# A change to a kernel

A Trainium2 kernel in raw Bass. Each change is traced through the code before it is run; then its result is given, and at the end why.

## The inputs

From the reference program:

~~~python
kernel_name = 'mk_audio_tower_d1_tok_audfeat256_r4_925321'
~~~

The reference program's inputs, by name, type and shape:

~~~text
x: float32 [128, 64, 750]
L0_tok_w: float32 [1, 64]
L0_tok_b: float32 [1]
L0_attn_w_qkv: float32 [192, 64]
L0_attn_b_qkv: float32 [192]
L0_attn_w_proj: float32 [64, 64]
L0_attn_b_proj: float32 [64]
L0_attn_scale: float32 []
L0_attn_riem_scale: float32 []
L0_attn_grassman_scale: float32 []
L0_attn_bn_gamma: float32 [24]
L0_attn_bn_beta: float32 [24]
L0_attn_bn_mean: float32 [24]
L0_attn_bn_var: float32 [24]
L0_attn_conv_w: float32 [8, 24]
L0_attn_conv_b: float32 [8]
L0_ffn_route_id: int32 [64]
L0_ffn_Wi: float32 [128, 64]
L0_ffn_bi: float32 [128]
L0_ffn_Wr: float32 [2, 16, 128, 128]
L0_ffn_br: float32 [2, 16, 128]
L0_ffn_Ws: float32 [2, 1, 128, 128]
L0_ffn_bs: float32 [2, 1, 128]
L0_ffn_Wo: float32 [64, 128]
L0_ffn_bo: float32 [64]
~~~

## The kernel

This version passes the check below. Parts that the changes do not touch are left out, as marked.

~~~python
from contextlib import ExitStack
import numpy as np
import concourse.bass as bass
import concourse.mybir as mybir
F32 = mybir.dt.float32
BF16 = mybir.dt.bfloat16
I32 = mybir.dt.int32
ALU = mybir.AluOpType
ACT = mybir.ActivationFunctionType
AX = mybir.AxisListType
B, C, T = 128, 64, 750
WIN = 8
N = (T + WIN - 1) // WIN
NP = 96
TP = N * WIN
H, D = 8, 8
PAIRS = B // 2
NT, NTAU = 6, 12
HID, EXP, LAYERS = 128, 16, 2
GP = 16
NG = PAIRS // GP
CP = 4
NCH = PAIRS // CP
HALF = TP // 2
LN_EPS = 1e-5
# ... lines 26 to 39 stand in the diff
        pool_step = ctx.enter_context(sem("pool_step"))
        dve_step = ctx.enter_context(sem("dve_step"))
# ... lines 42 to 47 stand in the diff
        key_order = ctx.enter_context(nc.sbuf_tensor("key_order", [128, 128], F32))
        head_order = ctx.enter_context(nc.sbuf_tensor("head_order", [128, 128], F32))
        row_sel = ctx.enter_context(nc.sbuf_tensor("row_sel", [128, 2, 32], F32))
        bn_rows = ctx.enter_context(nc.sbuf_tensor("bn_rows", [128, 4, 24], F32))
        dot_sum = ctx.enter_context(nc.sbuf_tensor("dot_sum", [128, 1], F32))
        w_in = ctx.enter_context(nc.sbuf_tensor("w_in", [128, 4, 64], F32))
        wi_in = ctx.enter_context(nc.sbuf_tensor("wi_in", [128, 64], F32))
        wo_in = ctx.enter_context(nc.sbuf_tensor("wo_in", [64, 128], F32))
        bias_in = ctx.enter_context(nc.sbuf_tensor("bias_in", [35, 128], F32))
        cols = k["cols"]
        tokw, conv2, conv_rows = cols[:, 5:6], cols[:, 24:32], cols[:, 32:56]
# ... lines 59 to 64 stand in the diff
        @block.sync
        def _(sp):
            def load(dst, src):
                sp.dma_start(dst, src).then_inc(param_in, 16)
# ... lines 69 to 71 left out
            load(k["bias_row"][:].rearrange("n b f -> n (b f)"), raw(p["rows"], 0, [[0, NP], [1, 2 * 3 * C]]))
            load(bn_rows[:].rearrange("p n f -> p (n f)"), raw(p["rows"], 2 * 3 * C, [[0, 128], [1, 4 * 3 * H]]))
# ... lines 74 to 82 left out
        def _(pool):
            done = 0
            def step(ins):
                nonlocal done
                done += 1
                ins.then_inc(pool_step, 1)
                pool.wait_ge(pool_step, done)
# ... lines 90 to 105 left out
            for b in range(2):
                q = slice(64 * b, 64 * b + 64)
# ... lines 108 to 110 left out
                                    pattern=[[-8, 16]], channel_multiplier=1))
            step(pool.affine_select(out=m, in_=m, compare_op=ALU.is_ge, fill=0.0, base=7,
                                    pattern=[[8, 16]], channel_multiplier=-1))
            diagonal(k["delta_q"][:], 0, [[-8, 16], [-1, 8]], 1)
# ... lines 115 to 126 stand in the diff
            def step(ins):
                nonlocal done
                done += 1
                ins.then_inc(dve_step, 1)
                dve.wait_ge(dve_step, done)
            step(dve.memset(x_g[:, :, :, T:TP], 0.0))
            dve.wait_ge(param_in, 16 * n_loads)
            dve.wait_ge(pool_step, marks["score_w"])
            step(dve.tensor_scalar(k["score_w"][:], k["score_w"][:], tokw, None, ALU.mult))
            marks["x"] = done
            step(dve.tensor_scalar(bn_rows[:, 3, :], bn_rows[:, 3, :], BN_EPS, None, ALU.add))
            step(dve.tensor_scalar(bn_col[:, :, 1], bn_col[:, :, 1], BN_EPS, None, ALU.add))
# ... lines 139 to 148 left out
            step(dve.tensor_tensor(k["conv_const"], k["conv_const"], dot_sum[:], ALU.add))
            step(dve.tensor_scalar(k["conv1"], k["conv1"], bn_col[:, 0, 0:1], cols[:, 6:7], ALU.mult, ALU.mult))
            step(dve.tensor_scalar(conv2, conv2, bn_col[:, 1, 0:1], cols[:, 7:8], ALU.mult, ALU.mult))
            dve.wait_ge(pool_step, marks["zeroed"])
            dve.wait_ge(pe_step, 1)
# ... lines 154 to 157 left out
            dve.wait_ge(pe_step, 2)
            for b in range(2):
                q = slice(64 * b, 64 * b + 64)
                for s in range(3):
                    step(dve.tensor_copy(k["w_tok"][q, b, 64 * s:64 * s + 64], k["w_bd"][q, s, q]))
                step(dve.tensor_copy(k["wi_bd"][q, b, :], ps_t[q, 1, 0:128]))
            step(dve.tensor_copy(k["wo_t"][:], ps_t[:, 1, 128:192]))
            step(dve.tensor_copy(k["ffn_bias"][:, 0:35], ps_t[:, 1, 192:227]))
            step(dve.tensor_copy(route_f[:, 0, :], k["route_in"][:, :]))
            step(dve.tensor_scalar(route_f[:, 1, :], route_f[:, 0, :], 0.0, None, ALU.is_ge))
            step(dve.tensor_scalar(route_f[:, 2, :], route_f[:, 0, :], float(EXP), None, ALU.is_lt))
            step(dve.tensor_tensor(route_f[:, 1, :], route_f[:, 1, :], route_f[:, 2, :], ALU.mult))
            step(dve.tensor_scalar(route_f[:, 3, :], route_f[:, 0, :], 0.0, float(EXP), ALU.max, ALU.min))
# ... lines 171 to 181 stand in the diff
            for n in range(2):
                q = slice(64 * n, 64 * n + 64)
                step(dve.tensor_copy(head_order[:, q].rearrange("p (x o) -> p x o", o=8),
                                     k["ident"][:, q].rearrange("p (o x) -> p x o", o=8)))
            step(dve.tensor_reduce(k["mask4"][:], k["mask16"][:].rearrange("p (j g) -> p g j", g=4), AX.X, ALU.add))
            step(dve.tensor_tensor(mix_rows[:].rearrange("p (m o) -> p m o", o=8),
                                   conv2.unsqueeze(1).broadcast_to([128, 4, 8]),
                                   delta4[:].unsqueeze(2).broadcast_to([128, 4, 8]), ALU.mult))
            marks["mix_rows"] = done
            dve.wait_ge(pe_step, 3)
            step(dve.tensor_copy(k["mix_w"][:], ps_t[:, 1, 256:288]))
            step(dve.tensor_copy(k["head_const"][:], ps_t[:, 1, 288:289]))
            step(dve.scalar_tensor_tensor(out=k["pad_bias"][:], in0=k["mask16"][:, 15:16], scalar=-PAD_GAP, in1=k["head_const"][:],
                                          op0=ALU.mult, op1=ALU.add))
        @block.scalar
        def _(act):
            load_quarter(act, p["x"], x_g, x_in, 0, 0, 0)
            act.wait_ge(dve_step, marks["bn"])
            act.activation(bn_rows[:, 3, :], bn_rows[:, 3, :], ACT.Sqrt).then_inc(act_step, 1)
            act.activation(bn_col[:, :, 1], bn_col[:, :, 1], ACT.Sqrt).then_inc(act_step, 1)
            act.wait_ge(pool_step, marks["pool"])
# ... lines 203 to 208 stand in the diff
            pe.wait_ge(pool_step, marks["score_w"])
            for s in range(4):
                mm = pe.transpose(ps_t[0:64, 0, s * 128:s * 128 + 128], w_in[:, s, :], k["ident"][:])
            mm = pe.transpose(ps_t[0:64, 1, 0:128], wi_in[:, :], k["ident"][:])
            for s in range(4):
                mm = pe.matmul(ps_t[64:128, 0, s * 128:s * 128 + 128], w_in[:, s, :], k["ident"][:], start=True, stop=True)
            mm.then_inc(pe_step, 1)
            pe.matmul(ps_t[64:128, 1, 0:128], wi_in[:, :], k["ident"][:], start=True, stop=True)
# ... lines 217 to 227 stand in the diff
def load_quarter(eng, x, x_g, x_in, g, a, q):
    rows = x.rearrange("b f t -> (b f) t").rearrange("(n p) t -> p n t", p=128)
# ... lines 230 to 241 stand in the diff
        stored = [ctx.enter_context(sem(f"stored{a}")) for a in range(2)]
        drained = [ctx.enter_context(sem(f"drained{h}")) for h in range(2)]
        def sb(name, shape, dt=F32):
# ... lines 245 to 255 stand in the diff
        std = sb("j_std", [NP, 2 * CP])
        rstd = sb("j_rstd", [NP, 2, 2 * CP])
        tok = sb("tok", [NP, 2, CP, 2, 192])
        own = sb("own", [128, 2 * CP, 4, D])
        ps_spread = ctx.enter_context(nc.psum_tensor("ps_spread", [128, 4, 512], F32))
        ps_c = bank("ps_c")
        ps_tok = ctx.enter_context(nc.psum_tensor("ps_tok", [NP, 2, 512], F32))
        block = ctx.enter_context(nc.Block())
# ... lines 264 to 269 stand in the diff
            c, odd = divmod(i - begun, 2)
            return c if not odd and 0 <= c < NCH else None
        @block.sync
        def _(sp):
            def load(m):
# ... lines 275 to 277 left out
                load_quarter(sp, x, x_g, x_in, g, g % 2, q)
            def store(c):
                a, batches = c % 2, slice(2 * CP * c, 2 * CP * (c + 1))
                for h in range(2):
                    sp.wait_ge(drained[h], c + 1)
                rows = tok[:, a].rearrange("p r b f -> p (r b) f")
                sp.dma_start(v_dram[batches].rearrange("b j f -> j b f"), rows[:, :, 128:192]).then_inc(stored[a], 16)
                sp.dma_start(qk_dram[batches].rearrange("b j f -> j b f"), rows[:, :, 0:128]).then_inc(stored[a], 16)
                sp.dma_start(top_dram[batches].rearrange("b m f -> m b f"), rows[0:D, :, 0:128]).then_inc(stored[a], 16)
            def kept_rows(g):
                for a in range(2):
                    sp.wait_ge(stored[a], 96 * (g + 1))
                sp.dma_start(qk_rows[0:NP, g], qk_dram[span(g, 2 * GP)].rearrange("b j f -> j b f")).then_inc(rows_in[g], 16)
# ... lines 291 to 300 left out
        @block.tensor
        def _(pe):
            def score(g, n):
                mm = score_pair(pe, x_g, x_in, ps_score, k, g % 2, n, g // 2)
# ... lines 305 to 323 stand in the diff
                if c:
                    pe.wait_ge(s["std_done"], c)
                    pe.wait_ge(s["gram_out"], c)
                pe.matmul(ps_c[:, 0:W], k["cent_w"][:], tokens[:, span(c, CP), :].rearrange("p r m -> p (r m)"),
# ... lines 328 to 333 left out
            def rows(c, h):
# ... lines 335 to 344 left out
            def grams(c):
# ... lines 346 to 348 left out
                for r in range(CP):
                    for b in range(2):
                        for j in range(4):
                            part = tok[0:N, c % 2, r, b, 32 * j:32 * j + 32]
# ... lines 353 to 359 stand in the diff
                c = chunk_at(i, 4)
                if c is not None:
                    variance(c)
                    rows(c, 0)
# ... lines 364 to 374 left out
        def parted(eng, g, part):
            a = g % 2
            if part == "hi":
                eng.wait_ge(s["weights_done"], g + 1)
                eng.activation(parts[0:64, a, 0, :], flat, ACT.Copy).then_inc(s["hi_done"], 1)
            if part == "rest":
                eng.wait_ge(s["hi_done"], g + 1)
                eng.tensor_tensor(rest[:], flat, parts[0:64, a, 0, :], ALU.subtract).then_inc(s["rest_done"], 1)
            if part == "mid":
                eng.wait_ge(s["rest_done"], g + 1)
                eng.activation(mid[:], rest[:], ACT.Copy).then_inc(s["mid_done"], 1)
                eng.wait_ge(s["mid_done"], g + 1)
                eng.activation(parts[64:128, a, 0, :], mid[:], ACT.Copy).then_inc(s["mid_moved"], 1)
            if part == "lo":
                eng.wait_ge(s["mid_done"], g + 1)
                eng.tensor_tensor(parts[0:64, a, 1, :], rest[:], mid[:], ALU.subtract).then_inc(s["lo_done"], 1)
        @block.scalar
        def _(act):
            def softmax(g, part):
                if part == 0:
                    if g:
                        act.wait_ge(s["scores_done"], g)
                    for quarter in range(4):
                        rows = slice(32 * quarter, 32 * quarter + 32)
                        half, at = divmod(quarter, 2)
                        out = act.activation(flat[32 * half:32 * half + 32, at * (TP // 4):(at + 1) * (TP // 4)], ps_score[rows, 0:TP // 4],
                                             ACT.Identity, bias=k["tok_bias"][rows])
                    out.then_inc(s["scores_out"], 1)
                if part == 1:
                    act.wait_ge(s["shifted"], g + 1)
                    act.activation(soft[:], soft[:], ACT.Exp).then_inc(s["exps"], 1)
                if part == 2:
                    parted(act, g, "hi")
                if part == 3:
                    parted(act, g, "mid")
            def odd_weights(i):
# ... lines 411 to 413 left out
                act.activation(halves(w_odd[:, i % 2, :]), ps_spread[:, 2:4, 0:HALF], ACT.Copy).then_inc(s["odd_out"], 1)
            def squares(c):
# ... lines 416 to 420 left out
                act.activation(xc[:].rearrange("p r m -> p (r m)"), ps_c[:, 0:W], ACT.Copy).then_inc(s["kept"], 1)
            def deviation(c):
                act.wait_ge(s["var_done"], c + 1)
                if c:
                    act.wait_ge(s["rstd_done"], c)
                act.activation(std[:], ps_c[0:NP, W:W + 2 * CP], ACT.Sqrt, bias=k["ln_eps"][0:NP, 0:1]).then_inc(s["std_done"], 1)
            def grams_out(c):
                act.wait_ge(s["gram_done"], c + 1)
# ... lines 429 to 436 stand in the diff
                    grams_out(c)
                c = chunk_at(i, 4)
                if c is not None:
                    deviation(c)
                if i < STEPS:
                    odd_weights(i)
                c = chunk_at(i, 3)
                if c is not None:
                    squares(c)
# ... lines 446 to 451 stand in the diff
                pool.wait_ge(s["gram_out"], c + 1)
                pool.tensor_tensor(own[:], own[:], k["mask4"][:].unsqueeze(1).unsqueeze(3).broadcast_to([128, 2 * CP, 4, D]), ALU.mult).then_inc(s["gram_owned"], 1)
                pool.wait_ge(s["gram_owned"], c + 1)
# ... lines 455 to 463 stand in the diff
                    pool.wait_ge(s["odd_out"], i + 1)
                    pool.tensor_tensor(odd, odd, w_odd[:, i % 2, :], ALU.mult).then_inc(s["odd_done"], 1)
                c = chunk_at(i, 5)
                if c is not None:
                    gram_sum(c)
                if i < STEPS - HP and i % HP == 5:
# ... lines 470 to 475 stand in the diff
                def over(view):
                    return view.unsqueeze(2).broadcast_to([64, N // 2, WIN])
                if part == 0:
                    dve.wait_ge(s["scores_out"], g + 1)
                    dve.tensor_reduce(stat[:, 0, :], soft[:], AX.X, ALU.max).then_inc(s["maxima"], 1)
                    dve.wait_ge(s["maxima"], g + 1)
                    dve.tensor_tensor(soft[:], soft[:], over(stat[:, 0, :]), ALU.subtract).then_inc(s["shifted"], 1)
                if part == 1:
                    dve.wait_ge(s["exps"], g + 1)
                    dve.tensor_reduce(stat[:, 1, :], soft[:], AX.X, ALU.add).then_inc(s["sums_done"], 1)
                    dve.wait_ge(s["sums_done"], g + 1)
                    dve.reciprocal(stat[:, 2, :], stat[:, 1, :]).then_inc(s["inv_done"], 1)
                    dve.wait_ge(s["inv_done"], g + 1)
                    dve.tensor_tensor(soft[:], soft[:], over(stat[:, 2, :]), ALU.mult).then_inc(s["weights_done"], 1)
            def product(i):
                even = x_g[:, (i // HP) % 2, 2 * (i % HP), :]
                dve.wait_ge(s["spread_done"], 2 * i + 1)
                dve.tensor_tensor(halves(even), halves(even), ps_spread[:, 0:2, 0:HALF], ALU.mult).then_inc(s["even_done"], 1)
            def pooled(i, odd):
                dve.wait_ge(s["odd_done" if odd else "even_done"], i + 1)
                dve.tensor_reduce(tokens[:, 2 * i + odd, 0:N], x_g[:, (i // HP) % 2, 2 * (i % HP) + odd, :].rearrange("p (w k) -> p w k", k=WIN),
                                  AX.X, ALU.add).then_inc(s["odd_pooled" if odd else "even_pooled"], 1)
            def pads(c):
                dve.wait_ge(s["odd_pooled"], 2 * c + 2)
                dve.wait_ge(s["even_pooled"], 2 * c + 2)
                dve.tensor_reduce(tokens[:, span(c, CP), N:NP], tokens[:, span(c, CP), N - 2:N].unsqueeze(3), AX.X, ALU.max).then_inc(s["ready"], 1)
            def inverse(c):
# ... lines 503 to 506 left out
                dve.reciprocal(rstd[:, c % 2], std[:]).then_inc(s["rstd_done"], 1)
            def rows_out(c, h):
# ... lines 509 to 514 left out
                for e in range(2):
                    for b in range(2):
                        r = 2 * h + e
                        out = dve.scalar_tensor_tensor(out=tok[:, a, r, b, :], in0=ps_tok[:, b, 192 * e:192 * e + 192],
# ... lines 519 to 526 stand in the diff
                c = chunk_at(i, 4)
                if c is not None:
                    inverse(c)
                    rows_out(c, 0)
# ... lines 531 to 535 left out
                if i < STEPS:
                    pooled(i, 0)
                c = chunk_at(i, 4)
                if c is not None:
# ... lines 540 to 545 stand in the diff
    last = max(lag for lag, _ in stages)
    def edge(c):
        for lag, part in stages:
            if 0 <= c - lag < count:
                part(c - lag, (c - lag) % 2)
# ... lines 551 to 553 left out
    with eng.Fori(peeled // 2, count // 2) as twice:
        for parity in range(2):
            for lag, part in stages:
# ... lines 557 to 561 left out
def orthogonalise(nc, p, gram, m_t, top_dram, qk_dram, qk_rows, rows_in, q_cm, k_cm, k):
    sem = nc.semaphore
    KH = 2 * H
    with ExitStack() as ctx:
        top_in = ctx.enter_context(sem("top_in"))
        aug_zero = ctx.enter_context(sem("aug_zero"))
        turned = ctx.enter_context(sem("turned"))
        top_turned = ctx.enter_context(sem("top_turned"))
        dve_step = ctx.enter_context(sem("dve_step"))
        roots = ctx.enter_context(sem("roots"))
        m_turned = ctx.enter_context(sem("m_turned"))
        experts_in = [ctx.enter_context(sem(f"experts_in{l}")) for l in range(LAYERS)]
        qk_done = ctx.enter_context(sem("qk_done"))
        qk_out = ctx.enter_context(sem("qk_out"))
        experts_done = ctx.enter_context(sem("experts_done"))
        experts_out = ctx.enter_context(sem("experts_out"))
# ... lines 578 to 580 left out
        rows = ctx.enter_context(nc.sbuf_tensor("head_rows", [128, KH, D, D], F32))
# ... lines 582 to 594 left out
        marks = {}
        @block.sync
        def _(sp):
            sp.dma_start(top[:].rearrange("p n k d -> p (n k d)"), top_dram.rearrange("b m f -> b (m f)")).then_inc(top_in, 16)
# ... lines 599 to 601 left out
            for g in range(2, NG):
                sp.wait_ge(qk_done, 2 * (g - 1) * (GP // CP))
                sp.dma_start(qk_rows[0:NP, g % 2], qk_dram[span(g, 2 * GP)].rearrange("b j f -> j b f")).then_inc(rows_in[g], 16)
# ... lines 605 to 610 left out
        def _(act):
            def queries_keys(c, a):
                for s, out in enumerate((q_cm, k_cm)):
# ... lines 614 to 619 left out
                    act.activation(dst, src, ACT.Copy).then_inc(qk_out, 1)
            act.wait_ge(top_in, 16)
            act.activation(aug[:, :, :, 2 * D:3 * D], top[:].rearrange("p n k d -> p k d n"), ACT.Copy).then_inc(top_turned, 1)
            for l in range(LAYERS):
                act.activation(k["ffn_w"][:, EXP, l, HID:HID + 1], k["ffn_bias"][:, 32 + l:33 + l], ACT.Copy)
                act.activation(k["ffn_w"][:, 0:EXP, l, HID], k["ffn_bias"][:, 16 * l:16 * l + 16], ACT.Identity,
                               bias=k["ffn_bias"][:, 32 + l:33 + l])
            for c in range(NCH // 2):
                queries_keys(c, c % 2)
            for n, (l, lo, hi) in enumerate(EXPERT_BANKS):
                if n == ROOTS_AT:
                    act.wait_ge(dve_step, DIAG_STEP)
                    act.activation(rs[:], diag[:], ACT.Sqrt).then_inc(roots, 1)
                act.wait_ge(experts_done, n + 1)
                act.activation(k["ffn_w"][:, lo:hi, l, 0:HID], ps_turn[:, 4 + n % 4, 0:HID * (hi - lo)].rearrange("p (e f) -> p e f", f=HID),
                               ACT.Copy).then_inc(experts_out, 1)
# ... lines 636 to 638 left out
        def _(dve):
            done = 0
            def count(ins):
                nonlocal done
                done += 1
                ins.then_inc(dve_step, 1)
            def step(ins):
                count(ins)
                dve.wait_ge(dve_step, done)
# ... lines 648 to 655 left out
            for j in range(D - 1):
# ... lines 657 to 665 left out
                for place, product in places:
                    dve.wait_ge(dve_step, done - 1)
                    count(dve.tensor_tensor(aug[:, :, j + 1:D, place], aug[:, :, j + 1:D, place], product[:, :, 0:left, :], ALU.subtract))
                dve.wait_ge(dve_step, done - 1)
            dve.wait_ge(dve_step, done)
# ... lines 671 to 711 left out
        def _(pe):
# ... lines 713 to 716 left out
            def queries_keys(c, a):
                pe.wait_ge(rows_in[c * CP // GP], 16)
# ... lines 719 to 749 left out
            pe.wait_ge(dve_step, marks["m"])
# ... lines 751 to 760 left out
def attend(nc, q_cm, k_cm, m_t, o_cm, v_dram, h, spare, out, k):
    sem = nc.semaphore
    SLOTS = 4
    with ExitStack() as ctx:
        names = ("m_ready keys_ready turned_ready mix_ready v_ready kt_done dots_done squared keyed mixed "
                 "max_done max_turned max_heads max_ready max_spread shift_done sub_done exp_done half_done sums_done av_done inv_done out_done")
        s = {n: ctx.enter_context(sem(n)) for n in names.split()}
        v_in = [ctx.enter_context(sem(f"v_in{a}")) for a in range(2)]
        q_in = [ctx.enter_context(sem(f"q_in{a}")) for a in range(2)]
        def sb(name, shape):
            return ctx.enter_context(nc.sbuf_tensor(name, shape, F32))
# ... lines 772 to 783 left out
        half = sb("half", [128, 2, 3, N])
# ... lines 785 to 793 left out
        f = {n: ctx.enter_context(sem("f_" + n)) for n in f_names.split()}
        stored = [ctx.enter_context(sem(f"out_stored{a}")) for a in range(2)]
# ... lines 796 to 800 left out
        rows = sb("rows", [N, 2, CP, 2 * C])
# ... lines 802 to 806 left out
        def flat(view):
# ... lines 808 to 826 left out
        def _(sp):
            def load(i, a):
# ... lines 829 to 833 left out
                for b in range(2):
                    src = v_dram[span(2 * i + b, 1)].rearrange("b (x t) f -> x (b t f)", t=NT)
                    sp.dma_start(v_rep[:, a, b, :], src.unsqueeze(1).broadcast_to([16, H, NT * C])).then_inc(v_in[a], 16)
            for i in range(PAIRS):
                load(i, i % 2)
            def store(c, a):
                sp.wait_ge(f["row_out"], c + 1)
                sp.dma_start(out[span(c, 2 * CP)].rearrange("b n f -> n b f"),
                             rows[:, a].rearrange("n r (b f) -> n (r b) f", b=2)).then_inc(stored[a], 16)
# ... lines 843 to 846 left out
        def _(pool):
# ... lines 848 to 856 left out
            def turning(i, a):
                if later(i, 2):
                    pool.wait_ge(s["kt_done"], i - 1)
                pool.tensor_tensor(m_blk[:, a], m_t[:, span(i, 1), :].broadcast_to([128, 16, D]),
                                   k["mask16"][:].unsqueeze(2).broadcast_to([128, 16, D]), ALU.mult).then_inc(s["m_ready"], 1)
            def halves(j, a):
                pool.wait_ge(s["exp_done"], 2 * j + 2)
                if later(j, 1):
                    pool.wait_ge(s["sums_done"], 2 * j)
                pool.tensor_tensor(half[:], prob[:, a, :, 0:3, :], prob[:, a, :, 3:6, :], ALU.add).then_inc(s["half_done"], 1)
# ... lines 867 to 902 left out
        def _(pe):
# ... lines 904 to 911 left out
            def dots(i, a, g):
# ... lines 913 to 918 left out
                for c in range(SLOTS):
                    for v in range(2):
                        for b in range(2):
                            rows = slice(64 * b, 64 * b + 64)
# ... lines 923 to 945 left out
            def denominators(j):
                pe.wait_ge(s["sums_done"], 2 * j + 2)
# ... lines 948 to 978 left out
            def step(i, a):
                dots(i, a, 0)
                if i + 2 < PAIRS:
                    turn_keys(i + 2, a)
                if i >= 1:
                    turn_max(i - 1)
                dots(i, a, 1)
                if i >= 1:
                    spread_max(i - 1)
                if i >= 2:
                    attended(i - 2, a)
                    denominators(i - 2)
                dots(i, a, 2)
                linear(i, a)
                mixing(i)
# ... lines 994 to 1016 left out
            def spread_squares(c, a):
                pe.wait_ge(f["squared"], c + 1)
                pe.matmul(bank_of(STAT_BANK)[:, 0:W], k["mean_w"][:], flat(f_sq[:, a]), start=True, stop=True).then_inc(f["var_done"], 1)
# ... lines 1020 to 1050 left out
            def turn(c, a):
# ... lines 1052 to 1068 left out
        def _(act):
            def exps(prev, a, v):
                act.wait_ge(s["sub_done"], 3 * prev + 2 * v + 1)
                if v == 0:
                    act.activation(prob[:, a, :, 0:3], prob[:, a, :, 0:3], ACT.Exp, bias=k["head_const"][:]).then_inc(s["exp_done"], 1)
                else:
                    act.activation(prob[:, a, :, 3], prob[:, a, :, 3], ACT.Exp, bias=k["head_const"][:])
                    act.activation(prob[:, a, :, 4:6], prob[:, a, :, 4:6], ACT.Exp, bias=k["pad_bias"][:]).then_inc(s["exp_done"], 1)
# ... lines 1077 to 1081 left out
            def step(i, a, has_prev, has_prev2, has_next2):
                if has_prev:
                    act.wait_ge(s["mixed"], 2 * i)
                squares(i, 0)
                squares(i, 1)
                if has_prev:
                    exps(i - 1, 1 - a, 0)
                squares(i, 2)
                if has_prev:
                    exps(i - 1, 1 - a, 1)
# ... lines 1092 to 1103 left out
            def root_of(c, a):
# ... lines 1105 to 1107 left out
                act.activation(std[:, a], rows_of(STAT_BANK), ACT.Sqrt, bias=k["ln_eps"][:, 0:1]).then_inc(f["std_done"], 1)
            def hidden_out(c, a):
                if later(c, 1):
                    act.wait_ge(f["lay_done"], 2 * CP * c)
                for b in range(2):
                    act.wait_ge(f["hid_done"], 2 * c + b + 1)
                    act.activation(flat(hid[:, 0, b]), bank_of(HID_BANKS[b])[:, 0:W], ACT.Relu, bias=k["ffn_bias"][:, 34:35]).then_inc(f["hid_out"], 1)
            def relus(c, a, l):
                if l and later(c, 1):
                    act.wait_ge(f["wo_done"], c)
                for r in (range(CP) if l == 0 else (0, 2)):
                    act.wait_ge(f["lay_done"], 2 * CP * c + CP * l + r + 1)
                    act.activation(hid[:, l + 1, :, r, :], pair_of(r).rearrange("p (b n) -> p b n", b=2), ACT.Relu,
                                   bias=w_sel[:, a, r, l, HID:HID + 1]).then_inc(f["act_out"], 1)
            def rows_out(c, a):
# ... lines 1123 to 1125 left out
                act.activation(rows[:, a].rearrange("p r f -> p (r f)"), bank_of(OUT_BANK)[0:N, :], ACT.Copy).then_inc(f["row_out"], 1)
# ... lines 1127 to 1133 left out
        def _(dve):
            def maxima(prev):
                for b in range(2):
                    dve.wait_ge(s["mixed"], 2 * prev + b + 1)
                    dve.tensor_reduce(top[:, b, :], bass.AP(ps_a[:].tensor, 1024 * b, [[4 * 512, 128], [1, N], [512, 2], [N, 3]]),
                                      AX.XY, ALU.max).then_inc(s["max_done"], 1)
            def key_blocks(i, a):
# ... lines 1141 to 1143 left out
                dve.tensor_tensor(k_blk[:, a, :, 1], ps_m[:, KT_AT:KT_AT + NP].rearrange("p (u m) -> p u m", m=4).unsqueeze(2).broadcast_to([128, NT * SLOTS, H, 4]),
                                  k["hmask"][:].unsqueeze(1).unsqueeze(3).broadcast_to([128, NT * SLOTS, H, 4]), ALU.mult).then_inc(s["turned_ready"], 1)
            def heads_max(prev):
                dve.wait_ge(s["max_turned"], prev + 1)
                dve.tensor_reduce(top_o[:], bass.AP(ps_a[:].tensor, REST, [[4 * 512, N], [1024, 2], [1, H], [H, 16]]), AX.X, ALU.max).then_inc(s["max_heads"], 1)
                dve.wait_ge(s["max_heads"], prev + 1)
                dve.tensor_reduce(top_e[:], top_o[:].unsqueeze(2).unsqueeze(4).broadcast_to([N, 2, 16, H, 1]), AX.X, ALU.max).then_inc(s["max_ready"], 1)
            def shifted(prev, a):
                dve.wait_ge(s["max_spread"], prev + 1)
                dve.tensor_scalar(shift[:], bass.AP(ps_a[:].tensor, 512 + REST, [[4 * 512, 128], [1024, 2], [1, N]]), k["head_const"][:], None, ALU.add).then_inc(s["shift_done"], 1)
# ... lines 1154 to 1156 left out
                dve.tensor_tensor(prob[:, a, :, 0:3], bass.AP(ps_a[:].tensor, 512 * BANK[0][0], [[4 * 512, 128], [512, 2], [N, 3], [1, N]]),
                                  shift[:].unsqueeze(2).broadcast_to([128, 2, 3, N]), ALU.subtract).then_inc(s["sub_done"], 1)
                for b in range(2):
                    dve.tensor_tensor(prob[:, a, b, 3:6], ps_a[:, BANK[b][1], 0:3 * N].rearrange("p (t n) -> p t n", t=3),
                                      shift[:, b, :].unsqueeze(1).broadcast_to([128, 3, N]), ALU.subtract).then_inc(s["sub_done"], 1)
            def summed(j, b):
# ... lines 1163 to 1165 left out
                dve.tensor_reduce(sums[:, b], half[:, b].rearrange("p t n -> p n t"), AX.X, ALU.add).then_inc(s["sums_done"], 1)
            def output(j):
                dve.wait_ge(s["av_done"], j + 1)
                dve.reciprocal(inv[:], ps_m[:, DEN_AT:DEN_AT + N]).then_inc(s["inv_done"], 1)
                dve.wait_ge(s["inv_done"], j + 1)
                dve.tensor_tensor(o_cm[:, span(j, 1), 0:N].rearrange("p i n -> p (i n)"), ps_m[:, AV_AT:AV_AT + N], inv[:], ALU.mult).then_inc(s["out_done"], 1)
            def step(i, a, has_prev, has_prev2, has_next2):
                if has_prev:
                    maxima(i - 1)
                if has_prev2:
                    summed(i - 2, 0)
                if has_prev:
                    heads_max(i - 1)
                if has_prev2:
                    summed(i - 2, 1)
                if has_prev:
                    shifted(i - 1, 1 - a)
                if has_prev2:
                    output(i - 2)
                if has_next2:
                    key_blocks(i + 2, a)
# ... lines 1187 to 1189 left out
            def residual(c, a):
# ... lines 1191 to 1193 left out
                dve.scalar_tensor_tensor(out=final[:], in0=rows_of(OUT_BANK), scalar=k["out_bias"],
                                         in1=chunk(h, c), op0=ALU.add, op1=ALU.add).then_inc(f["summed"], 1)
            def add(c, a):
                if not is_first(c):
                    add_to(c, a)
            def add_to(c, a):
                dve.wait_ge(f["proj_done"], c + 1)
                dve.scalar_tensor_tensor(out=chunk(h, c), in0=rows_of(STAT_BANK), scalar=k["proj_bias"],
                                         in1=chunk(h, c), op0=ALU.add, op1=ALU.add).then_inc(f["added"], 1)
            def normed(c, a):
                dve.wait_ge(f["std_done"], c + 1)
                dve.reciprocal(std[:, a], std[:, a]).then_inc(f["rstd_done"], 1)
# ... lines 1206 to 1208 left out
                dve.tensor_tensor(xn[:, a], rows_of(CENT_BANKS[a]), std[:, a], ALU.mult).then_inc(f["xn_done"], 1)
            def relus(c, a):
                if later(c, 1):
                    dve.wait_ge(f["wo_done"], c)
                for r in (1, 3):
                    dve.wait_ge(f["lay_done"], 2 * CP * c + CP + r + 1)
                    dve.tensor_scalar(hid[:, 2, :, r, :], pair_of(r).rearrange("p (b n) -> p b n", b=2),
                                      w_sel[:, a, r, 1, HID:HID + 1], 0.0, ALU.add, ALU.max).then_inc(f["dve_out"], 1)
# ... lines 1217 to 1227 left out
def audio_layer(nc, p, out, debug=None):
    with ExitStack() as ctx:
        def sb(name, shape, dt=F32):
            return ctx.enter_context(nc.sbuf_tensor(name, shape, dt))
# ... lines 1232 to 1245 left out
        tokens = sb("tokens", [128, PAIRS, NP])
        gram = sb("gram", [128, B, D])
        qk_rows = sb("qk_rows", [128, 2, 2 * GP, 2 * C])
        rows_in = [ctx.enter_context(nc.semaphore(f"rows_in{g}")) for g in range(NG)]
        v_dram = nc.dram_tensor("v_rows", (B, NP, C), F32).ap()
        qk_dram = nc.dram_tensor("qk_rows_kept", (B, NP, 2 * C), F32).ap()
        top_dram = nc.dram_tensor("top_rows", (B, D, 2 * C), F32).ap()
        with ExitStack() as first:
# ... lines 1254 to 1263 stand in the diff
            orthogonalise(nc, p, gram, m_t, top_dram, qk_dram, qk_rows, rows_in, q_cm, k_cm, k)
            attend(nc, q_cm, k_cm, m_t, q_cm, v_dram, tokens, qk_rows, out, k)
def laid_out(given):
    g = {name.replace("L0_", "").replace("attn_", "").replace("ffn_", ""): np.asarray(a) for name, a in given.items()}
# ... lines 1268 to 1289 left out
    rows = [np.tile(g["b_qkv"], 2), g["bn_gamma"], g["bn_beta"], g["bn_mean"], g["bn_var"]]
# ... lines 1291 to 1311 left out
~~~

## The check

Each version is built for the chip and then run in the instruction-level simulator with its race detector on. The run must end, and the outputs must be finite and agree with the reference within bounds. A version can fail by a data race, a semaphore race, a deadlock, NaN or inf, wrong values, a read of memory that it has not written, or a refusal by the build. The simulator fills memory that was never written with NaN and refuses most reads of bytes that still belong to an earlier tile. The race detector takes semaphore waits and drains, with what follows from them, as order. Queue order serves between TensorE's matmuls and transposes, except in the row-tile case below; on another engine it does not order a compute instruction's write after an earlier compute instruction's read, whatever the distance. It also counts as data races, when nothing orders them, two engines on one PSUM bank and 32-partition quadrant, reads included; two matmuls from different row tiles of one tiling mode into one bank and quadrant; and two Pool instructions in which different Q7 cores both read or both write the same 16 partitions, the cores being counted from each operand's start partition. A wait on an engine's compute instruction covers its earlier compute instructions. Most reads of SBUF or PSUM bytes last written under another tensor's name are refused, padding included.

## Change 1, to the kernel above

~~~diff
--- before.py
+++ after.py
@@ -26,14 +26,14 @@
 BN_EPS = 1e-5
 def raw(ap, offset, pattern):
     return bass.AP(ap.tensor, offset, pattern)
-def score_pair(pe, x_g, x_in, ps_score, k, a, n, turn):
+def score_pair(pe, x_g, x_in, ps_score, k, a, n, turn, pairs=GP):
     if n % 4 == 0:
         pe.wait_ge(x_in[a][n // 4], 16 * (turn + 1))
     for quarter in range(4):
         mm = pe.matmul(ps_score[32 * quarter:32 * quarter + 32, 0:TP // 4], k["score_w"][:, n, :],
-                       x_g[:, a, n, quarter * (TP // 4):(quarter + 1) * (TP // 4)], start=(n == 0), stop=(n == GP - 1))
+                       x_g[:, a, n, quarter * (TP // 4):(quarter + 1) * (TP // 4)], start=(n == 0), stop=(n == pairs - 1))
     return mm
-def constants(nc, p, x_g, x_in, ps_score, k):
+def constants(nc, p, x_g, x_in, ps_score, weights, k):
     sem = nc.semaphore
     with ExitStack() as ctx:
         param_in = ctx.enter_context(sem("param_in"))
@@ -42,6 +42,11 @@
         act_step = ctx.enter_context(sem("act_step"))
         pe_step = ctx.enter_context(sem("pe_step"))
         heads_done = ctx.enter_context(sem("heads_done"))
+        first_names = ("first_scored", "first_out", "first_exps", "first_hi", "first_rest", "first_mid")
+        first_scored, first_out, first_exps, first_hi, first_rest, first_mid = (ctx.enter_context(sem(n)) for n in first_names)
+        first_stat = ctx.enter_context(nc.sbuf_tensor("first_stat", [64, 3, N // 2], F32))
+        soft, rest, mid, parts = weights
+        flat = soft[:].rearrange("p w k -> p (w k)")
         ones = ctx.enter_context(nc.sbuf_tensor("ones", [128, 1], F32))
         mix_rows = ctx.enter_context(nc.sbuf_tensor("mix_rows", [128, 32], F32))
         delta4 = ctx.enter_context(nc.sbuf_tensor("delta4", [128, 4], F32))
@@ -59,6 +64,7 @@
         bn_col = cols[:, 8:12].rearrange("p (n v) -> p n v", n=2)
         route_f = ctx.enter_context(nc.sbuf_tensor("route_f", [1, 5, PAIRS], F32))
         ps_t = ctx.enter_context(nc.psum_tensor("ps_t", [128, 2, 512], F32))
+        ps_first = ctx.enter_context(nc.psum_tensor("ps_first", [128, 512], F32))
         block = ctx.enter_context(nc.Block())
         LOADS = []
         marks = {}
@@ -115,12 +121,17 @@
             for quarter in range(4):
                 diagonal(row_sel[32 * quarter:32 * quarter + 32, quarter % 2, :], 0, [[-1, 32]], 1)
             marks["pool"] = done
+            step(pool.memset(parts[64:128, :, 1, :], 0.0))
             pool.wait_ge(heads_done, 1)
             for t in range(NT):
                 step(pool.tensor_copy(k["vmask"][:, t, :], k["delta"][:]))
             step(pool.tensor_tensor(k["den_w"][:].rearrange("p (o d) -> p o d", o=8),
                                     k["delta"][:].unsqueeze(2).broadcast_to([128, 8, 8]),
                                     ones[:].unsqueeze(2).broadcast_to([128, 8, 8]), ALU.mult))
+            pool.wait_ge(first_hi, 1)
+            pool.tensor_tensor(rest[:], flat, parts[0:64, 1, 0, :], ALU.subtract).then_inc(first_rest, 1)
+            pool.wait_ge(first_mid, 1)
+            pool.tensor_tensor(parts[0:64, 1, 1, :], rest[:], mid[:], ALU.subtract)
         @block.vector
         def _(dve):
             done = 0
@@ -171,11 +182,22 @@
             step(dve.tensor_scalar(route_f[:, 3, :], route_f[:, 3, :], -float(EXP), None, ALU.add))
             step(dve.tensor_tensor(route_f[:, 3, :], route_f[:, 3, :], route_f[:, 1, :], ALU.mult))
             step(dve.tensor_scalar(k["route"][:, :], route_f[:, 3, :], float(EXP), None, ALU.add))
+            def over(view):
+                return view.unsqueeze(2).broadcast_to([64, N // 2, WIN])
+            dve.wait_ge(first_out, 1)
+            step(dve.tensor_reduce(first_stat[:, 0, :], soft[:], AX.X, ALU.max))
+            step(dve.tensor_tensor(soft[:], soft[:], over(first_stat[:, 0, :]), ALU.subtract))
+            marks["first_shifted"] = done
             dve.wait_ge(pool_step, marks["pool"])
             step(dve.tensor_reduce(k["delta"][:], k["delta_q"][:].rearrange("p q m -> p m q"), AX.X, ALU.add))
             step(dve.tensor_tensor(k["hmask"][:], k["mask16"][:, 0:8], k["mask16"][:, 8:16], ALU.add))
             dve.sem_inc(heads_done, 1)
             step(dve.tensor_tensor(k["cent_w"][:], k["ident"][:], k["mean_w"][:], ALU.subtract))
+            dve.wait_ge(first_exps, 1)
+            step(dve.tensor_reduce(first_stat[:, 1, :], soft[:], AX.X, ALU.add))
+            step(dve.reciprocal(first_stat[:, 2, :], first_stat[:, 1, :]))
+            step(dve.tensor_tensor(soft[:], soft[:], over(first_stat[:, 2, :]), ALU.mult))
+            marks["first_weights"] = done
             step(dve.tensor_tensor(delta4[:], k["delta"][:, 0:4], k["delta"][:, 4:8], ALU.add))
             step(dve.tensor_copy(key_order[:].rearrange("p (v h m) -> p v h m", v=2, m=4),
                                  k["ident"][:].rearrange("p (h v m) -> p v h m", v=2, m=4)))
@@ -203,6 +225,21 @@
             for half in range(2):
                 act.activation(k["pair_sel"][:, half].rearrange("p n (b c) -> p (n b) c", b=2),
                                row_sel[:, half, :].unsqueeze(2).broadcast_to([128, 32, C]), ACT.Copy)
+            act.wait_ge(first_scored, 1)
+            for quarter in range(4):
+                rows = slice(32 * quarter, 32 * quarter + 32)
+                half, at = divmod(quarter, 2)
+                out = act.activation(flat[32 * half:32 * half + 32, at * (TP // 4):(at + 1) * (TP // 4)], ps_first[rows, 0:TP // 4],
+                                     ACT.Identity, bias=k["tok_bias"][rows])
+            out.then_inc(first_out, 1)
+            act.wait_ge(dve_step, marks["first_shifted"])
+            act.activation(soft[:], soft[:], ACT.Exp).then_inc(first_exps, 1)
+            act.wait_ge(dve_step, marks["first_weights"])
+            act.activation(parts[0:64, 1, 0, :], flat, ACT.Copy).then_inc(first_hi, 1)
+            act.wait_ge(first_rest, 1)
+            act.activation(mid[:], rest[:], ACT.Copy).then_inc(first_mid, 1)
+            act.wait_ge(first_mid, 1)
+            act.activation(parts[64:128, 1, 0, :], mid[:], ACT.Copy)
         @block.tensor
         def _(pe):
             pe.wait_ge(param_in, 16 * n_loads)
@@ -217,11 +254,15 @@
             pe.transpose(ps_t[:, 1, 128:192], wo_in[:, :], k["ident"][0:64, 0:64])
             pe.transpose(ps_t[:, 1, 192:227], bias_in[0:35, :], k["ident"][0:35, 0:35]).then_inc(pe_step, 1)
             pe.wait_ge(dve_step, marks["x"])
+            for n in range(GP // 2):
+                mm = score_pair(pe, x_g, x_in, ps_first, k, 0, n, 0, GP // 2)
+            mm.then_inc(first_scored, 1)
             for n in range(GP):
+                if n == 3 * GP // 4:
+                    pe.wait_ge(dve_step, marks["mix_rows"])
+                    pe.matmul(ps_t[:, 1, 256:288], key_order[:], mix_rows[:], start=True, stop=True)
+                    pe.matmul(ps_t[:, 1, 288:289], head_order[:], k["conv_const"], start=True, stop=True).then_inc(pe_step, 1)
                 score_pair(pe, x_g, x_in, ps_score, k, 0, n, 0)
-            pe.wait_ge(dve_step, marks["mix_rows"])
-            pe.matmul(ps_t[:, 1, 256:288], key_order[:], mix_rows[:], start=True, stop=True)
-            pe.matmul(ps_t[:, 1, 288:289], head_order[:], k["conv_const"], start=True, stop=True).then_inc(pe_step, 1)
 GROUP_LOADS = GP // 4
 AHEAD_STEPS = 10
 PAD_GAP = 1e30
@@ -230,12 +271,12 @@
     at = g * GP + 4 * q
     eng.dma_start(x_g[:, a, 4 * q:4 * q + 4, 0:T],
                   rows[:, slice(at, at + 4) if isinstance(g, int) else bass.ds(at, 4), :]).then_inc(x_in[a][q], 16)
-def pool_project(nc, x, x_g, x_in, ps_score, tokens, gram, v_dram, qk_dram, top_dram, qk_rows, rows_in, k):
+def pool_project(nc, x, x_g, x_in, ps_score, weights, tokens, gram, v_dram, qk_dram, top_dram, qk_rows, rows_in, k):
     sem = nc.semaphore
     HP = GP // 2
     STEPS = PAIRS // 2
     with ExitStack() as ctx:
-        names = ("lo_zero scores_done scores_out maxima shifted exps sums_done inv_done weights_done hi_done rest_done "
+        names = ("scores_done scores_out maxima shifted exps sums_done inv_done weights_done hi_done rest_done "
                  "mid_done mid_moved lo_done spread_done even_done even_pooled odd_out odd_done odd_pooled "
                  "ready cent_done squared kept var_done std_done rstd_done tok_done gram_done gram_out gram_owned gram_halved gram_summed")
         s = {n: ctx.enter_context(sem("p_" + n)) for n in names.split()}
@@ -245,11 +286,8 @@
             return ctx.enter_context(nc.sbuf_tensor(name, shape, dt))
         def bank(name, rows=128):
             return ctx.enter_context(nc.psum_tensor(name, [rows, 512], F32))
-        soft = sb("soft", [64, N // 2, WIN])
-        rest = sb("rest", [64, HALF])
-        mid = sb("mid", [64, HALF], BF16)
+        soft, rest, mid, parts = weights
         stat = sb("stat", [64, 3, N // 2])
-        parts = sb("parts", [128, 2, 2, HALF], BF16)
         w_odd = sb("w_odd", [128, 2, TP])
         sq = sb("j_sq", [128, CP, NP])
         xc = sb("j_xc", [128, CP, NP])
@@ -264,6 +302,7 @@
         flat = soft[:].rearrange("p w k -> p (w k)")
         W = CP * NP
         AHEAD = [range(GP * n // AHEAD_STEPS, GP * (n + 1) // AHEAD_STEPS) if n < AHEAD_STEPS else range(0) for n in range(GP)]
+        AHEAD_FIRST = [range(2 * (n - 2), 2 * (n - 1)) if 2 <= n < 2 + GP // 2 else range(0) for n in range(GP)]
         def halves(view):
             return view.rearrange("p (a t) -> p a t", a=2)
         def chunk_at(i, begun):
@@ -305,19 +344,20 @@
                 if n == GP - 1:
                     mm.then_inc(s["scores_done"], 1)
             def spread(g, n):
-                if n == 0:
-                    if g < NG - 1:
-                        pe.wait_ge(s["scores_out"], g + 1)
+                if g < NG - 1 and n == (0 if g else 2):
+                    pe.wait_ge(s["scores_out"], g + 1)
+                if n == (0 if g else GP // 2):
                     pe.wait_ge(s["mid_moved"], g + 1)
                     pe.wait_ge(s["lo_done"], g + 1)
+                held = 1 if g == 0 and n < GP // 2 else g % 2
                 pe.wait_ge(s["odd_out" if n % 2 else "even_done"], g * HP + n // 2)
                 for half in range(2):
                     for part in range(2):
-                        mm = pe.matmul(ps_spread[:, 2 * (n % 2) + half, 0:HALF], k["pair_sel"][:, half, n, :], parts[:, g % 2, part, :],
+                        mm = pe.matmul(ps_spread[:, 2 * (n % 2) + half, 0:HALF], k["pair_sel"][:, half, n, :], parts[:, held, part, :],
                                        start=(part == 0), stop=(part == 1))
                 mm.then_inc(s["spread_done"], 1)
                 if g < NG - 1:
-                    for ahead in AHEAD[n]:
+                    for ahead in (AHEAD if g else AHEAD_FIRST)[n]:
                         score(g + 1, ahead)
             def centre(c):
                 pe.wait_ge(s["ready"], c + 1)
@@ -353,7 +393,6 @@
                             mm = pe.matmul(ps_c[32 * j:32 * j + 32, 64 * r + 32 * b:64 * r + 32 * b + 32], part, part,
                                            start=True, stop=True)
                 mm.then_inc(s["gram_done"], 1)
-            pe.wait_ge(s["lo_zero"], 1)
             for i in range(STEPS + 4):
                 if i < STEPS:
                     spread(i // HP, 2 * (i % HP))
@@ -429,8 +468,6 @@
                 if c:
                     act.wait_ge(s["gram_summed"], c)
                 act.activation(own[:].rearrange("p b g e -> p (b g e)"), ps_c[:, 0:256], ACT.Copy).then_inc(s["gram_out"], 1)
-            for part in range(4):
-                softmax(0, part)
             for i in range(STEPS + 4):
                 c = chunk_at(i, 5)
                 if c is not None:
@@ -446,6 +483,8 @@
                 if i < STEPS - HP:
                     for part in {4: (0, 1), 5: (2,), 6: (3,)}.get(i % HP, ()):
                         softmax(i // HP + 1, part)
+                for part in ((0, 1), (2,), (3,))[i] if i < 3 else ():
+                    softmax(0, part)
         @block.gpsimd
         def _(pool):
             def gram_sum(c):
@@ -455,9 +494,6 @@
                 pool.tensor_tensor(own[:, :, 0:2], own[:, :, 0:2], own[:, :, 2:4], ALU.add).then_inc(s["gram_halved"], 1)
                 pool.wait_ge(s["gram_halved"], c + 1)
                 pool.tensor_tensor(gram[:, span(c, 2 * CP), :], own[:, :, 0, :], own[:, :, 1, :], ALU.add).then_inc(s["gram_summed"], 1)
-            pool.memset(parts[64:128, :, 1, :], 0.0).then_inc(s["lo_zero"], 1)
-            parted(pool, 0, "rest")
-            parted(pool, 0, "lo")
             for i in range(STEPS + 4):
                 if i < STEPS:
                     odd = x_g[:, (i // HP) % 2, 2 * (i % HP) + 1, :]
@@ -470,6 +506,8 @@
                     parted(pool, i // HP + 1, "rest")
                 if i < STEPS - HP and i % HP == 6:
                     parted(pool, i // HP + 1, "lo")
+                if i in (1, 2):
+                    parted(pool, 0, ("rest", "lo")[i - 1])
         @block.vector
         def _(dve):
             def softmax(g, part):
@@ -519,8 +557,6 @@
                                                        scalar=rstd[:, a, 2 * r + b:2 * r + b + 1], in1=k["bias_row"][:, 0, :],
                                                        op0=ALU.mult, op1=ALU.add)
                 out.then_inc(drained[h], 1)
-            softmax(0, 0)
-            softmax(0, 1)
             for i in range(STEPS + 4):
                 if i < STEPS:
                     product(i)
@@ -540,6 +576,8 @@
                     rows_out(c, 1)
                 if i < STEPS - HP and i % HP in (4, 5):
                     softmax(i // HP + 1, i % HP - 4)
+                if i < 2:
+                    softmax(0, i)
 def span(c, n):
     return slice(c * n, c * n + n) if isinstance(c, int) else bass.ds(c * n, n)
 def staggered(eng, count, stages):
@@ -1254,10 +1292,12 @@
             x_g = first.enter_context(nc.sbuf_tensor("x_g", [128, 2, GP, TP], F32))
             k["score_w"] = first.enter_context(nc.sbuf_tensor("score_w", [128, GP, 32], F32))
             k["pair_sel"] = first.enter_context(nc.sbuf_tensor("pair_sel", [128, 2, GP, 128], BF16))
+            weights = [first.enter_context(nc.sbuf_tensor(name, shape, dt)) for name, shape, dt in (
+                ("soft", [64, N // 2, WIN], F32), ("rest", [64, HALF], F32), ("mid", [64, HALF], BF16), ("parts", [128, 2, 2, HALF], BF16))]
             ps_score = first.enter_context(nc.psum_tensor("ps_score", [128, 512], F32))
             x_in = [[first.enter_context(nc.semaphore(f"x_in{a}{q}")) for q in range(GROUP_LOADS)] for a in range(2)]
-            constants(nc, p, x_g, x_in, ps_score, k)
-            pool_project(nc, p["x"], x_g, x_in, ps_score, tokens, gram, v_dram, qk_dram, top_dram, qk_rows, rows_in, k)
+            constants(nc, p, x_g, x_in, ps_score, weights, k)
+            pool_project(nc, p["x"], x_g, x_in, ps_score, weights, tokens, gram, v_dram, qk_dram, top_dram, qk_rows, rows_in, k)
         k["ffn_w"] = sb("ffn_w", [128, EXP + 1, LAYERS, HID + 1])
         with nc.sbuf_tensor("q_cm", [128, PAIRS, NP], F32) as q_cm, nc.sbuf_tensor("k_cm", [128, PAIRS, NP], F32) as k_cm, \
                 nc.sbuf_tensor("m_t", [128, PAIRS, D], F32) as m_t:
~~~

### Trace

1. Hunks in diff order.
 - `score_pair`: gains `pairs=GP`, which sets `stop`.
 - `constants` arguments: gains `weights`; six semaphores `first_*`, `first_stat` [64,3,47], one PSUM bank `ps_first`.
 - Pool: `memset(parts[64:128, :, 1, :])` moves here; `rest` and lo are formed into `parts[0:64, 1, 1]`.
 - Vector: max, shift, sum, reciprocal and multiply on `soft`; marks `first_shifted`, `first_weights`.
 - Scalar: copy of `ps_first` into `flat`, Exp, hi, mid, and mid moved to `parts[64:128, 1, 0]`.
 - Tensor: 8 pairs into `ps_first`; the two `ps_t` matmuls move inside the `ps_score` loop at n = 12.
 - `pool_project`: `lo_zero` is removed; `soft/rest/mid/parts` come from outside; `AHEAD_FIRST`; `held`; `softmax(0, …)` and `parted(pool, 0, …)` move into trips 0 to 2.
 - `audio_layer`: allocates the four weight tensors in `first`.

2. Space. `constants` holds banks 1 (`ps_score`) + 2 (`ps_t`) + 1 (`ps_first`) = 4. `pool_project` holds 1 + 4 + 1 + 2 = 8, as before. The weight tensors only move outward, and the later scope keeps its total. `constants` grows by 1504 + 1504 + 752 + 3008 + 564 bytes, while its own tensors are a few KiB. `pool_project` alone has `tok` at 12288 and `w_odd` at 6016, so the peak is not raised by this.

3. Trace order of `marks`. The vector body is built before the scalar and tensor bodies, so `marks["first_shifted"]`, `marks["first_weights"]` and `marks["mix_rows"]` exist when used. Pool needs no mark from the vector body; it uses `first_hi` and `first_mid`.

4. PE, first scores. For n = 0..7 four matmuls each write `ps_first[32*quarter…, 0:188]`. n = 0 has `start`, whose zero region by the Trainium skill is the bank times the quadrants written, here one quadrant per quarter; n = 7 has `stop`. All 32 rows are written on each trip, so rows of pairs 8..15 hold finite numbers. `score_w` and the pad columns precede `marks["x"]`, and `x_in[0][0..1]` at 16 are waited on inside `score_pair`. `mm.then_inc(first_scored, 1)` is on the last matmul. ACT reads after it; PE then writes `ps_score`, another bank.

5. Is `k["tok_bias"]` ready for ACT now that it is read inside this block? Its writer is in left-out lines. If it is a parameter load, `first_scored` follows `pe.wait_ge(param_in, 16 * n_loads)`; if Pool builds it before `marks["pool"]`, ACT has waited for that. A later vector write would not be covered, but no printed line shows one.

6. Chain on `soft`. ACT writes, `first_out` = 1; DVE max and shift, each stepped; ACT waits for `first_shifted`, Exp, `first_exps`; DVE sums, inverts, multiplies; ACT waits for `first_weights`, writes hi, `first_hi`; Pool reads `flat` and hi, writes `rest`, `first_rest`; ACT writes `mid`, `first_mid`; ACT waits on it itself and writes `parts[64:128, 1, 0]`; Pool waits for `first_mid` and writes lo. Each semaphore has one increment, so no wait can be met by another. The new Pool operands start at partition 0, except the memset at 64, which `step` waits for.

7. Does a cycle arise? DVE stops at `first_out` before `heads_done`. ACT needs Pool's `marks["pool"]`, which stands before `pool.wait_ge(heads_done, 1)`, and PE's `first_scored`. PE needs `marks["x"]`, early on DVE, and `pe_step` 1 and 2 are given before the scores. At n = 12 PE waits for `mix_rows`, which DVE reaches after `first_exps`; that needs only `first_scored`, already issued. DVE's wait for `pe_step` 3 follows. No cycle in the printed lines.

8. `ps_t` bank 1 written mid-loop: DVE's copies from it (`wi_bd`, `wo_t`, `ffn_bias`) precede `mix_rows`, which PE waits for. `ps_score` accumulates in another bank, so its bits stay.

9. The last ACT and Pool writes to `parts` carry no increment. PE reads slot 1 in the next block at `spread(0, 0)`. What orders them is the block's end; the earlier program already needed it for `ps_score` (PE, no increment). For Pool's last write the same block end must serve. The removed `lo_zero` wait is covered by the block's end too, since the memset, which fills index 1 of both slots, now stands in this block.

10. Trips in `pool_project`.
 - i = 0: `spread(0, 0)` and `(0, 1)` use `held` = 1 with no score wait. ACT runs `odd_weights(0)`, then part 0 (`scores_out` = 1), then waits for `shifted` 1. DVE gives it after `product(0)`; any wait there for `odd_done` is met by Pool from `odd_out` 1, which ACT already gave.
 - i = 1: `spread(0, 2)` waits for `scores_out` 1, then scores pairs 0, 1 of group 1 into `ps_score`: ACT's reads are finished. DVE part 1 gives `weights_done` 1; ACT hi; Pool `rest`.
 - i = 2: ACT mid and `mid_moved` 1; Pool lo, `lo_done` 1.
 - i = 4: n = 8 waits for both at 1 and takes slot 0. No step waits on a later one.

11. `AHEAD_FIRST` gives range(0,2) at n = 2 up to range(14,16) at n = 9: 16 pairs, `scores_done` 1 at i = 4. ACT's `softmax(1, 0)` is at i = 4, as with the old ten steps. For g = 1, 2 the wait sits at n = 0 and `AHEAD` applies.

12. Could group 1 overwrite slot 1 while n = 7 still reads it? Hi for g = 1 waits for `weights_done` 2, issued by DVE at i = 5 after `product(5)`, which waited for `spread_done` 11; n = 7 is the eighth. Pool's lo follows `mid_done` 2 behind that. At i = 8 `held` = 1 again, after `mid_moved` 2 and `lo_done` 2.

13. Reuse of `soft`, `rest`, `mid`. At i = 4 ACT overwrites `flat`; Pool's read of it was waited for through `rest_done` 1 in mid at i = 2. Pool rewrites `rest` at i = 5 after `mid_done` 1. ACT rewrites `mid` after `rest_done` 2, which comes after Pool's lo of group 0.

14. Values. Softmax is over windows per row, so half-filled scores change only rows of pairs 8..15, which `pair_sel` for n < 8 does not select; they are finite, so zero times them is zero. Group 0 scoring is complete before `product` overwrites `x_g`.

15. Forecast: no fault follows from the printed lines. The riskiest new access is the read of `parts` slot 1 at `spread(0, 0)`, closed by the end of the block as for `pair_sel`; the remaining doubt is the unseen writer of `tok_bias`. The version is expected to pass.

Verdict before the run: it passes the check (chance of passing: 83 in 100).

### Result

The version passed the check. It also gave the right result on a Trainium2 chip.

## Why change 1 passed

A near version failed with a data race:

~~~text
RaceCondition: Serialization hazard (Pool instruction with Q7 core 0 writing SBUF partitions 64-79 then Pool instruction with Q7 core 4 writing SBUF partitions 64-79): the earlier instruction is Pool instruction #29 and engine Pool is only synchronized with Pool instructions through #28 when the current instruction issues; two Q7 cores both reading, or both writing, the same 16 SBUF partitions at the same time can corrupt data and hang the Pool engine (seen on trn2 hardware). Make the Pool engine wait for the earlier instruction's completion before it issues the current one.
Earlier instruction:
[cut]
~~~

From that version to this one:

~~~diff
--- before.py
+++ after.py
@@ -122,5 +122,5 @@
                 diagonal(row_sel[32 * quarter:32 * quarter + 32, quarter % 2, :], 0, [[-1, 32]], 1)
             marks["pool"] = done
-            pool.memset(parts[64:128, :, 1, :], 0.0)
+            step(pool.memset(parts[64:128, :, 1, :], 0.0))
             pool.wait_ge(heads_done, 1)
             for t in range(NT):
~~~

The tight spot is Pool's new `memset(parts[64:128, :, 1, :], 0.0)` in front of the 128-partition copies into `k["vmask"]`. Counted from the operand's start partition, the memset uses core 0 for partitions 64-79; a copy that starts at 0 uses core 4 there. The rule is in the check's statement and in the message: two Q7 cores may not both write the same 16 partitions unordered. The Trainium skill adds that consecutive Pool instructions are no barrier between cores.

`step(...)` closes it, because its `pool.wait_ge(pool_step, done)` holds Pool until the memset completes. The near version lacked only that wrapper. Its message has core 0, then core 4, writing 64-79, with Pool synchronized only through #28 and the memset likely #29; the second instruction is cut off, likely the first `vmask` copy. `pool.wait_ge(heads_done, 1)` does not help, since nothing before `dve.sem_inc(heads_done, 1)` waits for the memset.

In the earlier kernel the memset was protected otherwise. `parted(pool, 0, "rest")` and `"lo"` write no partition from 64 up, and the first full-width product waited for `odd_out`, which followed PE's `pe.wait_ge(s["lo_zero"], 1)`. The message reports the hazard on trn2 hardware; no chip run of the near version is shown. This version also gave the right result on a chip.

The trace in hindsight. The forecast was right. Step 6 decided it: it singles out the memset at 64 "which `step` waits for", though it does not count cores 0 and 4 or name the `vmask` copies. Its "Each semaphore has one increment" holds for the six `first_*` semaphores alone: `first_shifted` and `first_weights` are marks on `dve_step`, which has many, and those waits are sound because the marks are counts of stepped instructions. Step 15 calls the read of `parts` slot 1 the riskiest access; the near version broke at the memset.

Step 7, "that needs only `first_scored`", is false: Exp also waits for `marks["first_shifted"]`, and ACT earlier for `marks["pool"]`; both come earlier, so no cycle follows.

Step 5 rested on left-out lines for `tok_bias`, and step 9 on the block's end ordering the last writes; the pass settles both for the simulator's check.

To carry over. When a Pool instruction on a partition range that does not start at 0 is moved, count the Q7 cores from its start partition and find the wait or drain between it and each earlier or later Pool instruction in which a different core also reads, or also writes, the same 16 partitions.
